# A change to a kernel

A Trainium2 kernel in raw Bass. Each change is traced through the code before it is run; then its result is given, and at the end why.

## The inputs

From the reference program:

~~~python
kernel_name = 'mk_xattn_ffn_d4_seqx_r8_0bc476'
~~~

The reference program's inputs, by name, type and shape:

~~~text
x: float32 [8, 128, 512]
ctx_4096: float32 [8, 128, 512]
mask_BxSxS2_bk0: bool [8, 128, 128]
mask_Bx1x4096_ff1: float32 [8, 1, 512]
mask_1x1xSxS2_ff0: float32 [1, 1, 128, 128]
L0_xattn_position_bias: float32 [32, 128, 128]
L0_xattn_ln_weight: float32 [512]
L0_xattn_w_q: float32 [4096, 512]
L0_xattn_w_k: float32 [4096, 512]
L0_xattn_w_v: float32 [4096, 512]
L0_xattn_w_out: float32 [512, 4096]
L0_ffn_w1: float32 [1376, 512]
L0_ffn_w3: float32 [1376, 512]
L0_ffn_w2: float32 [512, 1376]
L0_ffn_lora_A1: float32 [16, 512]
L0_ffn_lora_B1: float32 [1376, 16]
L0_ffn_lora_A3: float32 [16, 512]
L0_ffn_lora_B3: float32 [1376, 16]
L0_ffn_lora_A2: float32 [16, 1376]
L0_ffn_lora_B2: float32 [512, 16]
L1_xattn_Wq: float32 [64, 128]
L1_xattn_bq: float32 [64]
L1_xattn_Wk: float32 [64, 128]
L1_xattn_bk: float32 [64]
L1_xattn_Wv: float32 [64, 128]
L1_xattn_bv: float32 [64]
L1_xattn_Wo: float32 [128, 64]
L1_xattn_bo: float32 [128]
L1_ffn_c1_w: float32 [16, 512]
L1_ffn_c2_w: float32 [1792, 16]
L1_ffn_w1: float32 [1792, 512]
L1_ffn_w2t: float32 [1792, 512]
L2_xattn_Wq: float32 [4096, 512]
L2_xattn_Wk: float32 [1024, 512]
L2_xattn_Wv: float32 [1024, 512]
L2_xattn_Wo: float32 [512, 4096]
L2_xattn_q_norm_w: float32 [128]
L2_xattn_k_norm_w: float32 [128]
L2_ffn_W_base: float32 [512, 512]
L2_ffn_b_base: float32 [512]
L2_ffn_W_router: float32 [8, 512]
L2_ffn_A: float32 [8, 16, 512]
L2_ffn_B: float32 [8, 512, 16]
L3_xattn_Wq: float32 [512, 4096]
L3_xattn_bq: float32 [4096]
L3_xattn_Wkv: float32 [512, 2048]
L3_xattn_bkv: float32 [2048]
L3_xattn_Wo: float32 [4096, 512]
L3_xattn_bo: float32 [512]
L3_ffn_inter_w: float32 [512, 2048]
L3_ffn_inter_b: float32 [2048]
L3_ffn_output_w: float32 [2048, 512]
L3_ffn_output_b: float32 [512]
~~~

## The kernel

This version passes the check below. Parts that the changes do not touch are left out, as marked.

~~~python
from contextlib import ExitStack
import numpy as np
import concourse.bass as bass
from concourse import mybir
F32 = mybir.dt.float32
F32R = mybir.dt.float32r
I32 = mybir.dt.int32
U8 = mybir.dt.uint8
ALU = mybir.AluOpType
ACT = mybir.ActivationFunctionType
AX = mybir.AxisListType
P = 128
B = 8
S = 128
D = 512
DC = D // P
T = B * S
HALF = T // 2
BH = B // 2
# ... lines 20 to 22 left out
NPAIR = NH // 2
EPS = 1e-5
# ... lines 25 to 28 left out
C_IDENT = 0
C_ONES = 128
C_HEADS = 256
C_ZERO = 264
# ... lines 33 to 36 left out
V_LNW, V_BQ3, V_BK3, V_BV3, V_QN, V_KN, V_BI = 0, 4, 36, 44, 52, 53, 57
V_BQ1, V_BK1, V_BV1 = 89, 91, 93
V_COUNT = 94
def wait(engine, semaphore, value):
    if isinstance(value, int) and value <= 0:
        return
    engine.wait_ge(semaphore, value)
# ... lines 44 to 46 left out
        self.before = before
        self.after = dict(before)
# ... lines 49 to 52 left out
    def wait(self, engine, name, n):
        if isinstance(n, int) and n <= 0:
            return
        engine.wait_ge(self.semaphores[name], n + self.before.get(name, 0))
class Attention:
    def __init__(self, layer, stage, semaphores, before):
        self.layer = layer
        self.scale = float(P) ** -0.5
        self.stage = stage
        self.own_kv = layer == 0
        self.normed = layer == 2
        self.first = self.OWN_FIRST if self.own_kv else self.SHARED_FIRST
# ... lines 65 to 67 left out
        self.ring = 4 if self.own_kv else 5
# ... lines 69 to 74 left out
        totals = dict(split=self.tiles * NG, high_w=self.tiles * NG, sfull=units, rowmax=units if layer == 3 else 0, negmax=units,
                      exps=units, rinv=units, pready=units, tfull=turns, tfree=turns, pv=units, high=units,
                      low=units, outfull=B * NPAIR, added=B * NPAIR, sfree=units if layer != 3 else 0,
# ... lines 78 to 84 left out
            totals["landed", i] = 16 * self.tiles // self.ring * NG
        self.events = Events(semaphores, before, totals)
# ... lines 87 to 108 left out
    def slot(self, g, j, what):
        per, at = self.place(g, j, what)
        return at % self.ring
    def landing(self, g, j, what):
        per, at = self.place(g, j, what)
        return (per // self.ring) * g + (at // self.ring + 1)
# ... lines 115 to 137 left out
class FeedForward:
    def __init__(self, name, stage, kind, chunks, semaphores, before, small=(), row=None):
        self.name, self.stage, self.kind, self.chunks, self.row = name, stage, kind, chunks, row
        self.low_rank = kind != "gelu"
        self.what = ["in", "in2", "out"] if kind == "silu" else ["in", "out"]
        self.ring = 2 * len(self.what)
        n, halves, pre = chunks, 2 * chunks, int(self.low_rank)
# ... lines 145 to 158 left out
        self.events = Events(semaphores, before, totals)
# ... lines 160 to 180 left out
def mixture(sem):
    names = ("a_landed w_landed b_landed a_split w_split a_high w_high full copied route routed expd weighted "
             "turned high outfull added").split()
    return {n: sem(f"M2_{n}") for n in names}
def build(nc, ins, out):
    with ExitStack() as ctx:
# ... lines 187 to 190 left out
        def sem(name):
            return ctx.enter_context(nc.semaphore(name))
        x = sb("x", [P, B, D])
        ctxT = sb("ctxT", [P, 2, DC, T], F32R)
        with nc.sbuf_tensor("spread1", [P, 8 * T], F32) as spread1:
            pass
        xnT = sb("xnT", [P, 2, DC, T], F32R)
# ... lines 198 to 200 left out
        w_in = sb("w_in", [P, 2, 2, D], F32R)
        w_kv = sb("w_kv", [P, 2, 2, D], F32R)
        w_out = sb("w_out", [P, 4, 2, D], F32R)
        sq = sb("sq", [P, T])
        ring = sb("ring", [P, 6, D])
        big = sb("big", [P, 4, T])
# ... lines 207 to 209 left out
        ptbuf = sb("ptbuf", [P, 2, 512])
        mask_bytes = sb("mask_bytes", [P, T // 4], I32)
        maskadd = sb("maskadd", [P, B, S])
# ... lines 213 to 215 left out
        vecs = sb("vecs", [P, V_COUNT])
        kqn = sb("kqn", [P, 1])
        live = sb("live", [P, B])
        stats = sb("stats", [P, B, 6])
        moments = sb("moments", [P, B, 2])
        rstd = sb("rstd", [P, B])
        rrms = sb("rrms", [P, B])
        nw_v = sb("nw_v", [P, B])
        nw_t = sb("nw_t", [P, B])
# ... lines 225 to 241 left out
        with nc.sbuf_tensor("low_a2", [P, 11 * 96], F32R) as low_a2, nc.sbuf_tensor("low_b2", [96, D], F32R) as low_b2:
            pass
        spare = sb("spare", [P, 2 * T])
        wk3 = sb("wk3", [P, 192])
        kraw, diagonals = spare[:, 0:T], spare[:, T:2 * T]
        ident = consts[:, C_IDENT:C_IDENT + P]
        ones = consts[:, C_ONES:C_ONES + P]
        zeros512 = consts[:, C_ZERO:C_ZERO + 1].broadcast_to([P, 512])
# ... lines 250 to 253 left out
        outp = [bank(f"outp{i}") for i in range(2)]
        x_landed = [sem(f"x_landed{i}") for i in range(2)]
        consts_landed = sem("consts_landed")
        mask_landed = sem("mask_landed")
        ctx_landed = [sem(f"ctx_landed{i}") for i in range(4)]
        ctx_high = sem("ctx_high")
        ctx_split = sem("ctx_split")
# ... lines 261 to 268 stand in the diff
        flat = big[:, :, :].rearrange("p a n -> p (a n)")
        attention_sems = {n: sem("A_" + n if isinstance(n, str) else f"A_{n[0]}{n[1]}") for n in Attention.NAMES}
        ffn_sems = {n: sem("F_" + n if isinstance(n, str) else f"F_{n[0]}{n[1]}") for n in FeedForward.NAMES}
        LA = {0: Attention(0, 0, attention_sems, {})}
        LA[2] = Attention(2, 4, attention_sems, LA[0].events.after)
        LA[3] = Attention(3, 6, attention_sems, LA[2].events.after)
        a2_raw, b2_raw = sq[:, 0:11 * 16], sq[0:96, 11 * 16:11 * 16 + D]
        F0 = FeedForward("F0", 1, "silu", 11, ffn_sems, {}, small=[(a2_raw, ins["F0_a2"]), (b2_raw, ins["F0_b2"])])
        c2 = factors1[0:16, 0:14 * P]
        F1 = FeedForward("F1", 3, "pick", 14, ffn_sems, F0.events.after,
                         small=[(c2, ins["F1_c2"])])
        F3 = FeedForward("F3", 7, "gelu", 16, ffn_sems, F1.events.after, row=2)
        L1 = small_attention(sem)
        M2 = mixture(sem)
# ... lines 283 to 287 left out
        LA[0].before = LA[3].before = None
        F0.before, F1.before, LA[2].before, F3.before = (last_uses(A) for A in (LA[0], F0, F1, LA[3]))
# ... lines 290 to 292 left out
        def pe_matmuls(pe, bank_ap, w_ap, rhs, chunks=DC, first=True, last=True):
            for c in range(chunks):
                for n, (a, b) in enumerate(PASSES):
                    mm = pe.matmul(bank_ap, w_ap(a, c), rhs(b, c), start=first and c == 0 and n == 0,
# ... lines 297 to 301 left out
        def pe_out(pe, b, slots, last=True):
            for n, s in enumerate(slots):
                mm = pe_matmuls(pe, outp[b % 2][:, :], lambda a, c: acts[:, s, a, b * S:(b + 1) * S],
                                lambda a, c: w_out[:, s, a, :], chunks=1, first=n == 0,
                                last=last and n == len(slots) - 1)
            return mm
        def dve_rsqrt(dve, y, arg, tmp, shifted, newton, calls):
            base = calls * 9
            dve.tensor_scalar(tmp.bitcast(I32), arg.bitcast(I32), 1, None, ALU.logical_shift_right).then_inc(shifted, 1)
            dve.wait_ge(shifted, calls * 2 + 1)
            dve.tensor_scalar(y.bitcast(I32), tmp.bitcast(I32), -1.0, float(RSQRT_MAGIC), ALU.mult,
                              ALU.add).then_inc(shifted, 1)
            dve.wait_ge(shifted, calls * 2 + 2)
            for n in range(3):
                dve.tensor_tensor(tmp, y, arg, ALU.mult).then_inc(newton, 1)
                dve.wait_ge(newton, base + (3 * n + 1))
                dve.scalar_tensor_tensor(tmp, tmp, -0.5, y, ALU.mult, ALU.mult).then_inc(newton, 1)
                dve.wait_ge(newton, base + (3 * n + 2))
                dve.scalar_tensor_tensor(y, tmp, 1.5, y, ALU.add, ALU.mult).then_inc(newton, 1)
                dve.wait_ge(newton, base + (3 * n + 3))
        probs = (tbuf, pbuf)
# ... lines 323 to 334 stand in the diff
        def dve_ln_rstd(dve, n, half):
            cols = slice(half * BH, half * BH + BH)
            dve.wait_ge(ln_moments, 8 * n + half * BH + BH)
            dve.tensor_scalar(nw_v[:, cols], moments[:, cols, 1], EPS, None, ALU.add).then_inc(ln_rstd, 1)
# ... lines 339 to 368 stand in the diff
            if b >= 4:
                pe.wait_ge(ln_low, 8 * m + b - 3)
            for c in range(DC):
                mm = pe.transpose(ln_banks[b % 4][:, c * P:(c + 1) * P], normed[b % 4][:, c * P:(c + 1) * P], ident)
            mm.then_inc(ln_full, 1)
        def act_ln_high(act, n, b):
# ... lines 375 to 400 stand in the diff
            pe.wait_ge(ln_low, 8 * ln_no(A.stage) + BH * (half + 1))
            pe_project(pe, w_kv, 1, xnT, half).then_inc(A.events["pfull", half], 1)
        def take_low_rank(act, A, half):
            A.events.wait(act, ("pfull", half), 1)
            if A.kind == "silu":
                act.activation(low_in[:, half * HALF:(half + 1) * HALF], proj[half][:, :], ACT.Copy, scale=2.0)\
                   .then_inc(A.events["pfree", half], 1)
                return
            act.activation(big[0:48, 0, half * HALF:(half + 1) * HALF], proj[half][0:48, :], ACT.Copy).then_inc(A.events["pfree", half], 1)
        def take_low_part(dve, A, half):
            A.events.wait(dve, ("pfree", half), 1)
            cols = slice(half * HALF, (half + 1) * HALF)
            for rows in (slice(32, 64), slice(96, 128)):
                dve.scalar_tensor_tensor(low_in[rows, cols], proj[half][rows, :], 2.0, low_in[rows, cols].bitcast(F32),
# ... lines 415 to 422 stand in the diff
            for F in (F0, F1):
                if F.stage == n:
# ... lines 425 to 432 stand in the diff
                for b in range(4, B):
                    pe_ln_turn(pe, n, b)
        def first_take(engine, on_act, n, what):
            for A in LA.values():
                if A.stage == n:
                    take_projection(engine, on_act, A, 0, 0, what)
        def act_tail(act, n):
            if n not in LN_STAGES:
                return
            for b in range(BH):
                act_ln_high(act, n, b)
            for what in "kv":
                first_take(act, True, n, what)
            for F in (F0, F1):
                if F.stage == n:
                    take_low_rank(act, F, 0)
            for b in range(BH, B):
# ... lines 450 to 459 stand in the diff
                if b == early:
                    dve_ln_rstd(dve, n, 0)
                    if turned:
                        dve_ln_norm(dve, n, 0)
                        dve_ln_norm(dve, n, 1)
                elif b == early + 1 and turned:
                    dve_ln_norm(dve, n, 2)
                    dve_ln_norm(dve, n, 3)
                elif b >= B - 2 and turned:
                    dve_ln_low(dve, n, b - (B - 2))
            if n > 7:
                return
            for b in range(2, BH if turned else 2):
                dve_ln_low(dve, n, b)
            dve_ln_rstd(dve, n, 1)
            if turned:
                for what, b in (("k", 4), ("v", 6)):
                    dve_ln_norm(dve, n, b)
                    dve_ln_norm(dve, n, b + 1)
                    first_take(dve, False, n, what)
                for b in range(4, B):
                    dve_ln_low(dve, n, b)
        def attention_sp(sp, A):
            m = A.events
            wk, wv, wq, wo = (ins[f"L{A.layer}_{k}"] for k in ("wk", "wv", "wq", "wo"))
            def load(g, j, what):
                h = GH * g + j
                if A.layer == 0 and what == "k":
                    m.wait(sp, "masked", 2 * h - 2)
                    sp.dma_start(biasbuf[:, j % 2, :],
                                 ins["position_bias"][bass.ds(h, 1)].rearrange("a p n -> (a p) n"))\
                      .then_inc(m["bias_landed", j % 2], 16)
                n = g if what in "kv" and not A.own_kv else h
                slot = A.slot(g, j, what)
                m.wait(sp, "split", A.tile(g, j, what) - (A.ring - 1))
                sp.dma_start(ring[:, slot, :], {"k": wk, "v": wv, "q": wq, "o": wo}[what][bass.ds(n, 1)]
                             .rearrange("a p n -> (a p) n")).then_inc(m["landed", slot], 16)
# ... lines 497 to 504 stand in the diff
            group(NG - 1)
        def attention_pool(pool, A):
            m = A.events
# ... lines 508 to 515 stand in the diff
            def split_q(g, j):
                if A.layer == 3 and isinstance(g, int) and g == 0 and j == 0:
                    pool.wait_ge(M2["full"], B)
                if not (isinstance(g, int) and g == 0 and j < 2):
                    before = (g, j - 2) if j >= 2 else (g - 1, j + 2)
                    m.wait(pool, ("pfull", 1), A.projection(*before, "q") + 1)
                split(g, j, "q", w_in, j % 2)
            def split_o(g, j):
                if not (isinstance(g, int) and g == 0):
                    m.wait(pool, "outfull", B * (2 * g + (j // 2 - 1)))
                elif j == 0:
                    wait_before(pool, A, out=True)
                    if A.layer == 3:
                        LA[2].events.wait(pool, "outfull", B * NPAIR)
                split(g, j, "o", w_out, j)
            def split_kv(g, j, what):
                if A.own_kv:
                    if not (isinstance(g, int) and g == 0 and j < 2):
# ... lines 534 to 551 left out
            if A.layer == 3:
                LA[2].events.wait(pool, ("pfull", 1), LA[2].projections * NG)
# ... lines 554 to 565 left out
        def needed(A, g, j):
# ... lines 567 to 574 left out
            if A.normed:
                return found + ([(g + 1, 0, "k")] if j == 1 else [(g + 1, 0, "v")] if j == GH - 1 else [])
            return [(g + 1, 0, "k")] + found if j == 2 else found + ([(g + 1, 0, "v")] if j == GH - 1 else [])
        def turned_for_sums(A, g, j):
            return [new for new in needed(A, g, j) if A.normed and new[2] != "v"]
        def last_sums(g, j):
            return 5 * g + (2, 3, 4 if is_last_group(g) else 5, 6)[j]
        def spreads(A, g, j):
            return A.normed and j == 2 and not is_last_group(g)
        def new_values(A, g, j):
            return A.new_kv((j + 1) % GH) and not (isinstance(g, int) and g == NG - 1 and j == GH - 1)
        def pending(A, g, j):
            if isinstance(g, int) and g == 0 and j < 2:
                return g, 0, [[]] * 5
            at = (g, 0) if j >= 2 else (g - 1, 1)
            if j % 2 == 0:
                return (*at, [[0], [1], [2], [3], [4]] if A.own_kv else [[0, 1], [2], [3], [4], []])
            return (*at, [[], [5], [6], [7], []] if A.new_kv((j + 1) % GH) else [[5], [6], [7], [], []])
        def newton_calls(g, j):
# ... lines 594 to 607 stand in the diff
                if what == "q" and isinstance(g, int) and g == 0 and j == 0:
                    pe.wait_ge(ln_low, 8 * ln_no(A.stage) + BH * (half + 1))
                pe_project(pe, w, slot, act, half).then_inc(m["pfull", half], 1)
        def attention_pe(pe, A):
            m = A.events
            unit = lambda g, j, half: 2 * (GH * g + j) + half
            project = lambda g, j, what, squares=None: project_head(pe, A, g, j, what, squares)
            def use_turn(n):
                m.wait(pe, "tfree", n)
            def turn_values(g, j, half):
                use_turn(A.turn(g, j, f"V{half}"))
                if half == 0:
                    k = A.projection(*after(g, j), "v") if not (isinstance(g, int) and g < 0) else 1
                    for i in range(2):
                        m.wait(pe, ("pfree", i), k + 1)
                for b in range(BH):
                    mm = pe.transpose(turn[:, b * P:(b + 1) * P], vT[:, (half * BH + b) * S:(half * BH + b + 1) * S], ident)
                mm.then_inc(m["tfull"], 1)
            def turn_for_sums(g, j, what, taken):
                c = rms_call(g, j, what)
                src = kraw if what == "k" else qT
                for half in range(2):
# ... lines 630 to 633 left out
                    for b in range(BH):
                        t = slice((half * BH + b) * S, (half * BH + b + 1) * S)
                        mm = pe.transpose(proj[half][:, b * P:(b + 1) * P], src[:, t], ident)
                    mm.then_inc(m["qturned"], 1)
            def spread(g, j, g2, half):
# ... lines 639 to 641 left out
                for b in range(half * BH, (half + 1) * BH):
                    mm = pe.matmul(turn[:, (b % BH) * P:(b % BH + 1) * P], ones, diagonals[:, b * P:(b + 1) * P],
                                   start=True, stop=True)
                mm.then_inc(m["tfull"], 1)
            def out_product(g, pair, bs):
                p = 2 * g + pair
                if bs[0] == 0:
                    m.wait(pe, "low", 4 * (p + 1))
                    m.wait(pe, "split", A.tile(g, 2 * pair + 1, "o") + 1)
# ... lines 651 to 653 left out
            def scores(g, j):
                for half in range(2):
# ... lines 656 to 661 left out
                    for b in range(BH):
                        t = slice((half * BH + b) * S, (half * BH + b + 1) * S)
                        mm = pe.matmul(score[half][:, b * P:(b + 1) * P], qT[:, t], kT[:, t], start=True, stop=True)
                    mm.then_inc(m["sfull"], 1)
            def step(g, j):
# ... lines 667 to 675 left out
                for half in range(2):
# ... lines 677 to 679 left out
                    for b in range(BH):
                        mm = pe.transpose(turn[:, b * P:(b + 1) * P], probs[j % 2][:, half, b * P:(b + 1) * P], ident)
                    mm.then_inc(m["tfull"], 1)
                    out_at(1 + half)
                    m.wait(pe, "tfree", n + 1)
                    m.wait(pe, "low", unit(g, j, half))
                    if A.normed and half == 0:
                        m.wait(pe, "newton", 9 * newton_calls(g, j))
                    for b in range(BH):
                        mm = pe.matmul(heado[:, b * P:(b + 1) * P], v[:, (half * BH + b) * S:(half * BH + b + 1) * S],
# ... lines 690 to 735 left out
        def take_projection(engine, on_act, A, g, j, what):
            m = A.events
            half = 0 if on_act else 1
            m.wait(engine, ("pfull", half), A.projection(g, j, what) + 1)
            dst = {"k": kraw if A.normed else kT, "v": vT, "q": qT}[what][:, half * HALF:(half + 1) * HALF]
            bias = None
            if A.layer == 3:
                base, n = {"k": (V_BK3, g), "v": (V_BV3, g), "q": (V_BQ3, GH * g + j)}[what]
                bias = vecs[:, bass.ds(base + n, 1)]
            copy_projection(engine, on_act, dst, proj[half][:, :], bias).then_inc(m["pfree", half], 1)
        def take_values(engine, on_act, A, g, j):
# ... lines 747 to 749 left out
            dst = v[:, half * HALF:(half + 1) * HALF]
            copy_projection(engine, on_act, dst, turn[:, :], None).then_inc(m["tfree"], 1)
        def attention_act(act, A):
# ... lines 753 to 763 left out
            def exps(g, j, half):
                u = 2 * (GH * g + j) + half
                dst = probs[j % 2][:, half, :]
                src = score[half] if A.layer == 3 else dst
                scale = A.scale if A.layer == 3 else 1.0
                m.wait(act, "negmax", u + 1)
                for b in range(BH):
                    a = act.activation(dst[:, b * P:(b + 1) * P], src[:, b * P:(b + 1) * P], ACT.Exp,
                                       bias=negmax[:, half, b:b + 1], scale=scale,
                                       accum_out=rowsum[:, half, b:b + 1])
                a.then_inc(m["exps"], 1)
            def step(g, j):
# ... lines 776 to 782 left out
                for half in range(2):
                    u = 2 * (GH * g + j) + half
                    m.wait(act, "tfull", A.turn(g, j, f"T{half}") + 1)
                    act.activation(ptbuf[:, half, :], turn[:, :], ACT.Copy).then_inc(m["tfree"], 1)
                    m.wait(act, "pv", u + 1)
                    act.activation(acts[:, j, 0, half * HALF:(half + 1) * HALF], heado[:, :], ACT.Copy)\
                       .then_inc(m["high"], 1)
# ... lines 790 to 796 left out
            if A.normed:
                sum_squares(0, 0, "k")
            take_projection(act, True, A, 0, 0, "q")
            if A.normed:
                sum_squares(0, 0, "q")
            take_values(act, True, A, -1, 3)
            exps(0, 0, 0)
            if A.own_kv:
# ... lines 805 to 810 stand in the diff
            with act.Fori(1, NG - 1) as g:
                group(g)
            group(NG - 1)
            for F in (F0, F3):
                if F.stage == A.stage + 1:
                    ffn_act_first(act, F)
            act_tail(act, A.stage + 1)
        def prepare_low_b(dve, j):
            pieces = ((sq[:, :], slice(0, T)), (ring[:, 4, 0:11 * P - T], slice(T, 11 * P)))
            i = j % 2
            rows, others = slice(64 * i, 64 * i + 64), slice(64 - 64 * i, 128 - 64 * i)
            if j < 2:
                dve.wait_ge(b_landed, 32)
                dve.memset(low_b[others, i, :].bitcast(F32), 0.0).then_inc(b_high, 1)
                for raw, cols in pieces:
                    dve.tensor_copy(low_b[rows, i, cols], raw[rows, :]).then_inc(b_high, 1)
                return
            dve.wait_ge(b_high, 6)
            for raw, cols in pieces:
# ... lines 830 to 832 left out
        def attention_dve(dve, A):
            m = A.events
            def scores(g, j, half):
# ... lines 836 to 839 left out
                src = blocks(score[half][:, :])
                if A.layer == 0:
# ... lines 842 to 847 left out
                    dve.tensor_tensor(t, t, maskadd[:, half * BH:(half + 1) * BH, :], ALU.add).then_inc(m["masked"], 1)
                    m.wait(dve, "masked", u + 1)
                    src = t
                elif A.layer == 2:
# ... lines 852 to 857 left out
                    src = blocks(probs[j % 2][:, half, :])
                if A.layer != 3:
                    dve.tensor_reduce(negmax[:, half, 0:BH], src, AX.X, ALU.max, negate=True).then_inc(m["negmax"], 1)
                    return
                dve.tensor_reduce(rowmax[:, half, 0:BH], src, AX.X, ALU.max).then_inc(m["rowmax"], 1)
# ... lines 863 to 865 left out
            def normalise(g, j, half):
# ... lines 867 to 870 left out
                if A.layer == 0:
                    dve.tensor_tensor(rinv[:, half, 0:BH], rinv[:, half, 0:BH], live[:, half * BH:(half + 1) * BH],
                                      ALU.mult).then_inc(m["rlive"], 1)
# ... lines 874 to 877 left out
            def rms(g, j, what, lows=0):
                m.wait(dve, "low", lows)
                c = rms_call(g, j, what)
                dst = rk if what == "k" else rq
                m.wait(dve, "squared", 2 * c + 2)
                scratch = score[0] if what == "k" else heado
                mean, work = scratch[:, 0:B], scratch[:, B:2 * B]
                dve.tensor_scalar(mean, sumsq[:, :], 1.0 / P, EPS, ALU.mult, ALU.add).then_inc(m["meaned"], 1)
                m.wait(dve, "meaned", c + 1)
                dve_rsqrt(dve, dst[:, :], mean, work, m["shifted"], m["newton"], c)
            def make_diagonals():
                for b in range(B):
                    a = dve.tensor_scalar(diagonals[:, b * P:(b + 1) * P], ident, rk[:, b:b + 1], None, ALU.mult)
                a.then_inc(m["diag"], 1)
            def norm_keys(g, j, g2, half):
                cols = slice(half * HALF, (half + 1) * HALF)
                m.wait(dve, "tfull", A.turn(g, j, f"B{half}") + 1)
                m.wait(dve, ("pfree", half), A.projection(g2, 0, "k") + 1)
# ... lines 896 to 901 stand in the diff
            def step(g, j):
                out_g, pair, at_place = pending(A, g, j)
                def add_at(place):
                    for b in at_place[place]:
                        add(2 * out_g + pair, b)
                ahead = scored(g, j)
                for half in range(2) if ahead else ():
                    scores(*ahead, half)
                for n in needed(A, g, j):
                    take_projection(dve, False, A, *n)
                if spreads(A, g, j):
                    rms(g + 1, 0, "k")
# ... lines 914 to 916 left out
                for half in range(2):
                    add_at(1 + half)
                    u = 2 * (GH * g + j) + half
                    m.wait(dve, "high", u + 1)
                    cols = slice(half * HALF, (half + 1) * HALF)
                    dve.tensor_tensor(acts[:, j, 1, cols], heado[:, :], acts[:, j, 0, cols].bitcast(F32), ALU.subtract)\
                       .then_inc(m["low"], 1)
# ... lines 924 to 941 left out
            if A.normed:
                dve.wait_ge(ln_low, 8 * ln_no(A.stage) + B)
# ... lines 944 to 978 left out
        def ffn_sp(sp, A):
            m = A.events
            if A.low_rank:
                sp.dma_start(brow[:, :], ins[f"{A.name}_pre"]).then_inc(m["pre_landed"], 16)
                for dst, src in A.small:
                    sp.dma_start(dst, src).then_inc(m["small_landed"], 16)
            def chunks(g, js):
                for j in js:
                    c = GH * g + j
                    for k, what in enumerate(A.what):
                        n = A.tile(g, j, k)
                        slot = (len(A.what) * j + k) % A.ring
# ... lines 991 to 994 left out
        def ffn_pool_tiles(pool, A, g, j):
            m = A.events
            for k, what in enumerate(A.what):
                r = (len(A.what) * j + k) % A.ring
                dst = {"in": w_in[:, j % 2], "in2": w_kv[:, j % 2], "out": w_out[:, j]}[what]
                m.wait(pool, "high_w", A.tile(g, j, k) + 1)
# ... lines 1001 to 1043 left out
        def ffn_pe(pe, A):
            m = A.events
            pre = int(A.low_rank)
            low = big[0:48, 0, :]
            def second_low(g, j):
                c = GH * g + j
                for half in range(2):
# ... lines 1051 to 1053 left out
                    for k in range(2):
                        mm = pe.matmul(ln_banks[half][0:96, :], low_a2[:, c * 96:(c + 1) * 96],
# ... lines 1056 to 1058 left out
            def out_product(p, slots, bs, last):
                if bs[0] == 0:
                    m.wait(pe, "low", 4 * p + 2 * len(slots))
                    m.wait(pe, "split", A.out_tile(p, slots))
                for b in bs:
                    m.wait(pe, "added", B * p + (b - 1))
                    more = last and A.kind == "silu"
                    mm = pe_out(pe, b, slots, last=not more)
                    if more:
# ... lines 1068 to 1070 left out
                        mm = pe.matmul(outp[b % 2][:, :], low_in[0:96, b * S:(b + 1) * S], low_b2[:, :], start=False, stop=True)
                    mm.then_inc(m["outfull"], 1)
            def chunks(g, js):
                for j in js:
                    c = GH * g + j
                    first = isinstance(c, int) and c == 0
                    if A.kind == "pick":
                        for half in range(2):
                            if half == 0:
                                m.wait(pe, "equal", 2 * c)
                            for b in range(BH):
                                t = half * BH + b
                                mm = pe.matmul(score[half][:, b * P:(b + 1) * P], low[0:16, t * S:(t + 1) * S],
                                               c2[:, bass.ds(P * c, P)], start=True, stop=True)
                            mm.then_inc(m["sfull"], 1)
                    m.wait(pe, "split", A.tile(g, j, 0) + 1)
# ... lines 1087 to 1100 left out
                        m.wait(pe, "split", A.tile(g, j, 1) + 1)
# ... lines 1102 to 1551 left out
        def l1_dve(dve, add_of):
# ... lines 1553 to 1590 left out
            def normalise(b, half):
                dve.wait_ge(m["inverted"], PATCH * b + 2 * half + 2)
                cols = slice(2 * half * P, 2 * (half + 1) * P)
# ... lines 1594 to 1646 left out
            def add(b):
# ... lines 1648 to 1653 left out
        HL = ER + EXPERTS
# ... lines 1655 to 1660 left out
            LA[2].events.wait(sp, "split", LA[2].tiles * NG)
# ... lines 1662 to 1683 left out
        def m2_pe(pe):
            m = M2
            pe.wait_ge(m["a_split"], 1)
            for b in range(B):
                pe.wait_ge(ln_low, 8 * ln_no(5) + b + 1)
                wait(pe, m["copied"], b - 1)
                mm = pe_matmuls(pe, proj[b % 2][:, 0:HL], lambda a, c: xnT[:, a, c, b * S:(b + 1) * S],
                                lambda a, c: w_low[:, c, a, :])
                mm.then_inc(m["full"], 1)
# ... lines 1693 to 1697 left out
            def turn_weighted(b):
                wait(pe, m["high"], b - 1)
                pe.transpose(proj[b % 2][:, 0:P], hl[:, b, 0:ER], ident).then_inc(m["turned"], 1)
            def product(b):
# ... lines 1702 to 1705 left out
                pe.wait_ge(m["high"], b + 1)
# ... lines 1707 to 1710 left out
            pe.wait_ge(m["b_landed"], 16)
# ... lines 1712 to 1714 left out
        def m2_act(act):
# ... lines 1716 to 1718 left out
            for b in range(B):
                act.wait_ge(m["turned"], b + 1)
                wait(act, m["outfull"], b - 1)
                act.activation(ptbuf[:, b % 2, 0:P], proj[b % 2][:, 0:P], ACT.Copy).then_inc(m["high"], 1)
            act_tail(act, 6)
        def m2_dve(dve):
            m = M2
            for b in range(B):
                dve.wait_ge(m["full"], b + 1)
# ... lines 1728 to 1737 left out
            dve.tensor_tensor(tbuf[:, 1, :].rearrange("p (b n) -> p b n", b=B), tbuf[:, 1, :].rearrange("p (b n) -> p b n", b=B),
                              less, ALU.mult).then_inc(m["route"], 1)
            dve.wait_ge(m["route"], 3)
            dve.tensor_tensor(tbuf[:, 0, :], tbuf[:, 0, :], tbuf[:, 1, :], ALU.add).then_inc(m["route"], 1)
# ... lines 1742 to 1745 left out
            dve.tensor_reduce(rt[0], wide[0], AX.X, ALU.add).then_inc(m["route"], 1)
            dve.wait_ge(m["route"], 7)
            dve.wait_ge(m["expd"], 1)
            dve.scalar_tensor_tensor(rt[2], rt[0], 1.5, rt[1], ALU.is_lt, ALU.mult).then_inc(m["routed"], 1)
            dve.wait_ge(m["routed"], 1)
            dve.tensor_reduce(rowmax[:, 1, :], rt[2], AX.X, ALU.add).then_inc(m["routed"], 1)
# ... lines 1752 to 1754 left out
            dve.scalar_tensor_tensor(rt[3], rt[2], 2.0, rinv[:, 0, :].unsqueeze(2).broadcast_to([P, B, EXPERTS]),
                                     ALU.mult, ALU.mult).then_inc(m["routed"], 1)
            dve.wait_ge(m["routed"], 4)
            act_hl = hl[:, :, 0:ER].rearrange("p b (e r) -> p b e r", e=EXPERTS)
            dve.tensor_tensor(act_hl, act_hl, rt[3].unsqueeze(3).broadcast_to([P, B, EXPERTS, RANK]), ALU.mult)\
               .then_inc(m["weighted"], 1)
            add_row(dve, 0)
            def add(b):
                dve.wait_ge(m["outfull"], b + 1)
# ... lines 1764 to 1799 stand in the diff
            dve.tensor_reduce(live[:, :], maskadd[:, :, :], AX.X, ALU.max).then_inc(mask_made, 1)
            dve.wait_ge(mask_made, 2)
            dve.tensor_scalar(live[:, :], live[:, :], -1.0, None, ALU.is_gt).then_inc(mask_made, 1)
            dve.wait_ge(mask_made, 3)
        def finish_sp(sp):
            for b in range(B):
                F3.events.wait(sp, "added", B * (F3.chunks // 2 - 1) + b + 1)
                sp.dma_start(out[:, b, :], x[:, b, :]).then_inc(out_landed, 16)
            sp.wait_ge(out_landed, 16 * B)
        block = ctx.enter_context(nc.Block())
# ... lines 1810 to 1817 stand in the diff
            LA[0].events.wait(sp, "pv", 2 * NH)
            ffn_sp(sp, F0)
            l1_sp(sp)
            ffn_sp(sp, F1)
            F1.events.wait(sp, "split", 2 * F1.chunks)
            sp.dma_start(maskadd[:, 0, :], ins["mask2"]).then_inc(mask_landed, 16)
            attention_sp(sp, LA[2])
# ... lines 1825 to 1827 left out
            attention_sp(sp, LA[3])
            row_sp(sp, 2, "F3_bias")
            LA[3].events.wait(sp, "split", LA[3].tiles * NG)
# ... lines 1831 to 1833 left out
        def _(pool):
            start_pool(pool)
            attention_pool(pool, LA[0])
# ... lines 1837 to 1841 left out
            ffn_pool(pool, F1)
            attention_pool(pool, LA[2])
            m2_pool(pool)
            attention_pool(pool, LA[3])
            ffn_pool_first(pool, F3)
            ffn_pool(pool, F3)
# ... lines 1848 to 1854 stand in the diff
            ffn_pe(pe, F1)
            attention_pe(pe, LA[2])
            m2_pe(pe)
            attention_pe(pe, LA[3])
            ffn_pe(pe, F3)
        @block.scalar
# ... lines 1861 to 1867 stand in the diff
            ffn_act(act, F1)
            attention_act(act, LA[2])
            m2_act(act)
            attention_act(act, LA[3])
            ffn_act(act, F3)
        @block.vector
        def _(dve):
            start_dve(dve)
            attention_dve(dve, LA[0])
            ffn_dve(dve, F0)
            ffn_dve(dve, F1)
            dve.wait_ge(mask_landed, 32)
            attention_dve(dve, LA[2])
            m2_dve(dve)
            attention_dve(dve, LA[3])
# ... lines 1883 to 1901 left out
def layout(inputs):
# ... lines 1903 to 1908 left out
    vecs = np.zeros((P, V_COUNT), np.float32)
# ... lines 1910 to 1914 left out
    for at, name in ((V_BQ1, "bq"), (V_BK1, "bk")):
        for s in range(2):
            vecs[:96, at + s] = np.tile(i[f"L1_xattn_{name}"][32 * s:32 * s + 32], 3)
# ... lines 1918 to 1958 left out
def kernel(**inputs):
# ... lines 1960 to 1963 left out
    ins = {k: nc.dram_tensor(f"in_{k}", a.shape, mybir.dt.from_np(a.dtype), kind="ExternalInput").ap()
# ... lines 1965 to 1969 left out
~~~

## The check

Each version is built for the chip and then run in the instruction-level simulator with its race detector on. The run must end, and the outputs must be finite and agree with the reference within bounds. A version can fail by a data race, a semaphore race, a deadlock, NaN or inf, wrong values, a read of memory that it has not written, or a refusal by the build. The simulator fills memory that was never written with NaN and refuses most reads of bytes that still belong to an earlier tile.

## Change 1, to the kernel above

~~~diff
--- before.py
+++ after.py
@@ -261,8 +261,8 @@
         mask_made = sem("mask_made")
         b_landed, b_high, b_split = sem("b_landed"), sem("b_high"), sem("b_split")
         kqn_made = sem("kqn_made")
-        ln_stats, ln_moments, ln_shifted, ln_newton, ln_rstd, ln_normed, ln_full, ln_high, ln_low, ln_rms, ln_kept = (
-            sem(f"ln_{n}") for n in "stats moments shifted newton rstd normed full high low rms kept".split())
+        ln_stats, ln_moments, ln_shifted, ln_newton, ln_rstd, ln_normed, ln_full, ln_high, ln_low, ln_rms, ln_scales, ln_kept = (
+            sem(f"ln_{n}") for n in "stats moments shifted newton rstd normed full high low rms scales kept".split())
         out_landed = sem("out_landed")
         row_landed = sem("row_landed")
         row_added = sem("row_added")
@@ -323,12 +323,13 @@
         normed = [tbuf[:, 0, :], tbuf[:, 1, :], pbuf[:, 0, :], pbuf[:, 1, :]]
         ln_banks = [turn, heado] + score
         ln_calls = [0]
+        first_normed = normed + [ptbuf[:, 0, :], ptbuf[:, 1, :]] + \
+            [maskadd[:, BH * i:BH * i + BH, :].rearrange("p b n -> p (b n)") for i in range(2)]
+        first_banks = ln_banks + outp
         LN_STAGES = [0, 1, 3, 4, 5, 6, 7]
         def ln_no(n):
             return LN_STAGES.index(n)
         def dve_ln_stats(dve, n, b):
-            if n == 0 and b % BH == 0:
-                dve.wait_ge(x_landed[b // BH], 16)
             dve.bn_stats(stats[:, b, :], x[:, b, :]).then_inc(ln_stats, 1)
             dve.wait_ge(ln_stats, 8 * n + b + 1)
             dve.bn_aggr(moments[:, b, :], stats[:, b, :]).then_inc(ln_moments, 1)
@@ -339,30 +340,13 @@
             dve.wait_ge(ln_rstd, 2 * n + half + 1)
             dve_rsqrt(dve, rstd[:, cols], nw_v[:, cols], nw_t[:, cols], ln_shifted, ln_newton, ln_calls[0])
             ln_calls[0] += 1
-            if n == 0:
-                dve.scalar_tensor_tensor(rrms[:, cols], rstd[:, cols], 1.0, rstd[:, cols], ALU.mult,
-                                         ALU.mult).then_inc(ln_rms, 1)
-                dve.wait_ge(ln_rms, 3 * half + 1)
-                dve.tensor_tensor(rrms[:, cols], rrms[:, cols], moments[:, cols, 1], ALU.mult).then_inc(ln_rms, 1)
-                dve.wait_ge(ln_rms, 3 * half + 2)
-                dve.tensor_scalar(nw_v[:, cols], rrms[:, cols], EPS, None, ALU.add).then_inc(ln_rms, 1)
-                dve.wait_ge(ln_rms, 3 * half + 3)
-                dve_rsqrt(dve, rrms[:, cols], nw_v[:, cols], nw_t[:, cols], ln_shifted, ln_newton, ln_calls[0])
-                ln_calls[0] += 1
         def dve_ln_norm(dve, n, b):
             m = ln_no(n)
             out_ap = normed[b % 4]
             if b >= 4:
                 dve.wait_ge(ln_full, 8 * m + b - 3)
             norm = dve.tensor_scalar(out_ap, x[:, b, :], moments[:, b, 0:1], rstd[:, b:b + 1], ALU.subtract, ALU.mult)
-            if n == 0:
-                norm.then_inc(ln_kept, 1)
-                dve.wait_ge(ln_kept, 2 * b + 1)
-                dve.tensor_tensor(x[:, b, :], x[:, b, :], out_ap, ALU.add).then_inc(ln_kept, 1)
-                dve.wait_ge(ln_kept, 2 * b + 2)
-                dve.tensor_scalar(out_ap, out_ap, rrms[:, b:b + 1], None, ALU.mult).then_inc(ln_normed, 1)
-            else:
-                norm.then_inc(ln_normed, 1)
+            norm.then_inc(ln_normed, 1)
         def pe_ln_turn(pe, n, b):
             m = ln_no(n)
             pe.wait_ge(ln_normed, 8 * m + b + 1)
@@ -375,26 +359,13 @@
             m = ln_no(n)
             act.wait_ge(ln_full, 8 * m + b + 1)
             src = ln_banks[b % 4][:, :].rearrange("p (c t) -> p c t", c=DC)
-            if n == 0:
-                for c in range(DC):
-                    a = act.activation(xnT[:, 0, c, b * S:(b + 1) * S], src[:, c, :], ACT.Copy,
-                                       scale=vecs[:, V_LNW + c:V_LNW + c + 1])
-            else:
-                a = act.activation(xnT[:, 0, :, b * S:(b + 1) * S], src, ACT.Copy)
-            a.then_inc(ln_high, 1)
+            act.activation(xnT[:, 0, :, b * S:(b + 1) * S], src, ACT.Copy).then_inc(ln_high, 1)
         def dve_ln_low(dve, n, b):
             m = ln_no(n)
             dve.wait_ge(ln_high, 8 * m + b + 1)
             src = ln_banks[b % 4][:, :].rearrange("p (c t) -> p c t", c=DC)
-            if n == 0:
-                for c in range(DC):
-                    a = dve.scalar_tensor_tensor(xnT[:, 1, c, b * S:(b + 1) * S], src[:, c, :],
-                                                 vecs[:, V_LNW + c:V_LNW + c + 1],
-                                                 xnT[:, 0, c, b * S:(b + 1) * S].bitcast(F32), ALU.mult, ALU.subtract)
-            else:
-                a = dve.tensor_tensor(xnT[:, 1, :, b * S:(b + 1) * S], src, xnT[:, 0, :, b * S:(b + 1) * S].bitcast(F32),
-                                      ALU.subtract)
-            a.then_inc(ln_low, 1)
+            dve.tensor_tensor(xnT[:, 1, :, b * S:(b + 1) * S], src, xnT[:, 0, :, b * S:(b + 1) * S].bitcast(F32),
+                              ALU.subtract).then_inc(ln_low, 1)
         def low_rank_product(pe, A, half):
             if half == 0:
                 A.events.wait(pe, "pre_split", 2)
@@ -415,8 +386,7 @@
                                          ALU.mult, ALU.subtract).then_inc(A.events["low_low"], 1)
         def pe_tail(pe, n, out_of):
             for b in range(B):
-                if out_of:
-                    out_of(b)
+                out_of(b)
                 if n in LN_STAGES and b >= B - 2:
                     for k in range(2):
                         pe_ln_turn(pe, n, 2 * (b - (B - 2)) + k)
@@ -425,8 +395,6 @@
                     low_rank_product(pe, F, 0)
             for A in LA.values():
                 if A.stage == n:
-                    if n == 0:
-                        pe.wait_ge(ctx_split, 8)
                     for what in "kv":
                         project_head(pe, A, 0, 0, what)
             if n in LN_STAGES:
@@ -450,10 +418,9 @@
                 act_ln_high(act, n, b)
         def dve_tail(dve, n, add_of):
             turned = n in LN_STAGES
-            early = BH if add_of else BH - 1
+            early = BH
             for b in range(B):
-                if add_of:
-                    add_of(b)
+                add_of(b)
                 if n > 7:
                     continue
                 dve_ln_stats(dve, n, b)
@@ -497,8 +464,13 @@
             def group(n):
                 for what, ahead, j in A.block(n):
                     load(n + ahead, j, what)
-            for what, _, j in A.first:
+            for n, (what, _, j) in enumerate(A.first):
                 load(0, j, what)
+                if A.own_kv and n == 2:
+                    sp.dma_start(mask_bytes[:, :], ins["mask0"]).then_inc(mask_landed, 16)
+            if A.own_kv:
+                sp.dma_start(sq[:, :], ins["F0_b"][:, 0:T]).then_inc(b_landed, 16)
+                sp.dma_start(ring[:, 4, 0:11 * P - T], ins["F0_b"][:, T:11 * P]).then_inc(b_landed, 16)
             group(0)
             with sp.Fori(1, NG - 1) as g:
                 group(g)
@@ -508,8 +480,9 @@
             def split(g, j, what, dst, slot):
                 n = A.tile(g, j, what)
                 r = A.slot(g, j, what)
-                m.wait(pool, ("landed", r), 16 * A.landing(g, j, what))
-                pool.tensor_tensor(dst[:, slot, 0, :], ring[:, r, :], zeros512, ALU.add).then_inc(m["high_w"], 1)
+                if not (A.own_kv and isinstance(g, int) and g == 0 and (what, 0, j) in A.first[:3]):
+                    m.wait(pool, ("landed", r), 16 * A.landing(g, j, what))
+                    pool.tensor_tensor(dst[:, slot, 0, :], ring[:, r, :], zeros512, ALU.add).then_inc(m["high_w"], 1)
                 m.wait(pool, "high_w", n + 1)
                 pool.tensor_tensor(dst[:, slot, 1, :], ring[:, r, :], dst[:, slot, 0, :].bitcast(F32),
                                    ALU.subtract).then_inc(m["split"], 1)
@@ -594,14 +567,14 @@
             return 5 * g + (3, 4, 5, 7)[j] if not is_last_group(g) else 5 * g + (3, 4, 5, 5)[j]
         def rms_call(g, j, what):
             return 5 * g + (0 if what == "k" else j + 1)
-        def project_head(pe, A, g, j, what, squares=None):
+        def project_head(pe, A, g, j, what, squares=None, halves=(0, 1)):
             m = A.events
             n = A.projection(g, j, what)
             w, slot, act = {"k": (w_kv, 0, ctxT), "v": (w_kv, 1, ctxT), "q": (w_in, j % 2, xnT)}[what]
             if A.own_kv and what != "q" and j % 2:
                 w = w_kv2
             m.wait(pe, "split", A.tile(g, j, what) + 1)
-            for half in range(2):
+            for half in halves:
                 m.wait(pe, ("pfree", half), n)
                 if A.normed and squares is not None:
                     m.wait(pe, "squared", 2 * squares + (half + 1))
@@ -805,6 +778,11 @@
                 take_projection(act, True, A, 0, 1, "k")
             take_projection(act, True, A, 0, 1, "q")
             exps(0, 0, 1)
+            if A.own_kv:
+                act.wait_ge(ln_scales, 3)
+                for b in range(B):
+                    act.activation(x[:, b, :], x[:, b, :], ACT.Identity, bias=nw_t[:, b:b + 1], scale=nw_v[:, b:b + 1])\
+                       .then_inc(ln_kept, 1)
             if A.normed:
                 sum_squares(0, 1, "q")
             group(0)
@@ -896,6 +874,8 @@
                 dve.scalar_tensor_tensor(kT[:, cols], kraw[:, cols], kqn[:, 0:1], turn[:, :], ALU.mult, ALU.mult)\
                    .then_inc(m["tfree"], 1)
             def add(p, b):
+                if A.own_kv and isinstance(p, int) and p == 0:
+                    dve.wait_ge(ln_kept, b + 1)
                 m.wait(dve, "added", B * p + (b - B + 1))
                 m.wait(dve, "outfull", B * p + (b + 1))
                 dve.tensor_tensor(x[:, b, :], x[:, b, :], outp[b % 2][:, :], ALU.add).then_inc(m["added"], 1)
@@ -1764,36 +1744,105 @@
                 dve.tensor_tensor(x[:, b, :], x[:, b, :], outp[b % 2][:, :], ALU.add).then_inc(m["added"], 1)
                 dve.wait_ge(m["added"], b + 1)
             dve_tail(dve, 6, add)
+        def ctx_cols(n):
+            return slice((n % 2) * HALF, (n % 2 + 1) * HALF)
         def start_sp(sp):
             sp.dma_start(consts[:, :], ins["consts"]).then_inc(consts_landed, 16)
             sp.dma_start(vecs[:, :], ins["vecs"]).then_inc(consts_landed, 16)
+            for n in range(2):
+                sp.dma_start(x[:, 4 * n:4 * n + 4, :], ins["x"][:, 4 * n:4 * n + 4, :]).then_inc(x_landed[n], 16)
+            for n in range(4):
+                sp.dma_start(big[:, n, :], ins["ctxT"][:, n, :]).then_inc(ctx_landed[n], 16)
+        def start_pe(pe):
+            A = LA[0]
+            def turn_first(b):
+                pe.wait_ge(ln_normed, b + 1)
+                if b >= 6:
+                    pe.wait_ge(ln_low, b - 5)
+                for c in range(DC):
+                    mm = pe.transpose(first_banks[b % 6][:, c * P:(c + 1) * P], first_normed[b][:, c * P:(c + 1) * P], ident)
+                mm.then_inc(ln_full, 1)
+            turn_first(0)
+            turn_first(1)
+            pe.wait_ge(ctx_split, 8)
+            project_head(pe, A, 0, 0, "k", halves=[0])
+            for b in range(2, 6):
+                turn_first(b)
+            project_head(pe, A, 0, 0, "k", halves=[1])
+            for b in range(6, 8):
+                turn_first(b)
+            project_head(pe, A, 0, 0, "v")
+        def start_act(act):
+            A = LA[0]
+            def high_first(b):
+                act.wait_ge(ln_full, b + 1)
+                for c in range(DC):
+                    a = act.activation(xnT[:, 0, c, b * S:(b + 1) * S], first_banks[b % 6][:, c * P:(c + 1) * P], ACT.Copy,
+                                       scale=vecs[:, V_LNW + c:V_LNW + c + 1])
+                a.then_inc(ln_high, 1)
             for n in range(8):
-                if n % 4 == 0:
-                    sp.dma_start(x[:, n:n + 4, :], ins["x"][:, n:n + 4, :]).then_inc(x_landed[n // 4], 16)
-                if n == 4:
-                    sp.dma_start(mask_bytes[:, :], ins["mask0"]).then_inc(mask_landed, 16)
-                if n >= 4:
-                    sp.wait_ge(ctx_split, n - 3)
-                sp.dma_start(ring[:, n % 4, :], ins["ctxT"][:, n // 2, (n % 2) * HALF:(n % 2 + 1) * HALF])\
-                  .then_inc(ctx_landed[n % 4], 16)
-            sp.wait_ge(ctx_split, 8)
-        def start_act(act):
-            for n in range(8):
-                cols = slice((n % 2) * HALF, (n % 2 + 1) * HALF)
-                act.wait_ge(ctx_landed[n % 4], 16 * (n // 4 + 1))
-                act.activation(ctxT[:, 0, n // 2, cols], ring[:, n % 4, :], ACT.Copy).then_inc(ctx_high, 1)
+                act.wait_ge(ctx_landed[n // 2], 16)
+                act.activation(ctxT[:, 0, n // 2, ctx_cols(n)], big[:, n // 2, ctx_cols(n)], ACT.Copy).then_inc(ctx_high, 1)
+            for r, dst in enumerate((w_kv[:, 0, 0, :], w_kv[:, 1, 0, :], w_in[:, 0, 0, :])):
+                A.events.wait(act, ("landed", r), 16)
+                act.activation(dst, ring[:, r, :], ACT.Copy).then_inc(A.events["high_w"], 1)
+            for b in range(4):
+                high_first(b)
+            take_projection(act, True, A, 0, 0, "k")
+            for b in range(4, 7):
+                high_first(b)
+            take_projection(act, True, A, 0, 0, "v")
+            high_first(7)
         def start_pool(pool):
             pool.wait_ge(consts_landed, 32)
             for n in range(8):
-                cols = slice((n % 2) * HALF, (n % 2 + 1) * HALF)
                 pool.wait_ge(ctx_high, n + 1)
-                pool.tensor_tensor(ctxT[:, 1, n // 2, cols], ring[:, n % 4, :],
-                                   ctxT[:, 0, n // 2, cols].bitcast(F32), ALU.subtract).then_inc(ctx_split, 1)
+                pool.tensor_tensor(ctxT[:, 1, n // 2, ctx_cols(n)], big[:, n // 2, ctx_cols(n)],
+                                   ctxT[:, 0, n // 2, ctx_cols(n)].bitcast(F32), ALU.subtract).then_inc(ctx_split, 1)
         def start_dve(dve):
             dve.wait_ge(consts_landed, 32)
             dve.scalar_tensor_tensor(kqn[:, :], vecs[:, V_QN:V_QN + 1], LA[2].scale, vecs[:, V_KN:V_KN + 1], ALU.mult,
                                      ALU.mult).then_inc(kqn_made, 1)
-            dve_tail(dve, 0, None)
+            for b in range(B):
+                if b % BH == 0:
+                    dve.wait_ge(x_landed[b // BH], 16)
+                dve_ln_stats(dve, 0, b)
+            mean, var = moments[:, :, 0], moments[:, :, 1]
+            arg, work = outp[0][:, 0:B], outp[0][:, B:2 * B]
+            dve.wait_ge(ln_moments, B)
+            dve.tensor_scalar(arg, var, EPS, None, ALU.add).then_inc(ln_rstd, 2)
+            dve.wait_ge(ln_rstd, 2)
+            dve_rsqrt(dve, rstd[:, :], arg, work, ln_shifted, ln_newton, 0)
+            dve.tensor_tensor(work, rstd[:, :], rstd[:, :], ALU.mult).then_inc(ln_rms, 1)
+            dve.wait_ge(ln_rms, 1)
+            dve.tensor_tensor(work, work, var, ALU.mult).then_inc(ln_rms, 1)
+            dve.wait_ge(ln_rms, 2)
+            dve.tensor_scalar(arg, work, EPS, None, ALU.add).then_inc(ln_rms, 1)
+            dve.wait_ge(ln_rms, 3)
+            dve_rsqrt(dve, rrms[:, :], arg, work, ln_shifted, ln_newton, 1)
+            dve.tensor_tensor(rrms[:, :], rrms[:, :], rstd[:, :], ALU.mult).then_inc(ln_scales, 1)
+            dve.wait_ge(ln_scales, 1)
+            for b in range(B):
+                dve.tensor_scalar(first_normed[b], x[:, b, :], moments[:, b, 0:1], rrms[:, b:b + 1], ALU.subtract, ALU.mult)\
+                   .then_inc(ln_normed, 1)
+            keep, shift = nw_v, nw_t
+            dve.tensor_scalar(keep[:, :], rstd[:, :], 1.0, None, ALU.add).then_inc(ln_scales, 1)
+            dve.scalar_tensor_tensor(shift[:, :], rstd[:, :], -1.0, mean, ALU.mult, ALU.mult).then_inc(ln_scales, 1)
+            ln_calls[0] = 2
+            def low_first(b):
+                dve.wait_ge(ln_high, b + 1)
+                for c in range(DC):
+                    a = dve.scalar_tensor_tensor(xnT[:, 1, c, b * S:(b + 1) * S], first_banks[b % 6][:, c * P:(c + 1) * P],
+                                                 vecs[:, V_LNW + c:V_LNW + c + 1],
+                                                 xnT[:, 0, c, b * S:(b + 1) * S].bitcast(F32), ALU.mult, ALU.subtract)
+                a.then_inc(ln_low, 1)
+            for b in range(3):
+                low_first(b)
+            take_projection(dve, False, LA[0], 0, 0, "k")
+            for b in range(3, 7):
+                low_first(b)
+            take_projection(dve, False, LA[0], 0, 0, "v")
+            low_first(7)
             dve.wait_ge(mask_landed, 16)
             dve.tensor_scalar(maskadd[:, :, :].rearrange("p b n -> p (b n)"), mask_bytes[:, :].bitcast(U8), -1.0, MASKED, ALU.add, ALU.mult).then_inc(mask_made, 1)
             dve.wait_ge(mask_made, 1)
@@ -1810,8 +1859,6 @@
         @block.sync
         def _(sp):
             start_sp(sp)
-            sp.dma_start(sq[:, :], ins["F0_b"][:, 0:T]).then_inc(b_landed, 16)
-            sp.dma_start(ring[:, 4, 0:11 * P - T], ins["F0_b"][:, T:11 * P]).then_inc(b_landed, 16)
             attention_sp(sp, LA[0])
             sp.wait_ge(b_split, 4)
             LA[0].events.wait(sp, "split", LA[0].tiles * NG)
@@ -1848,7 +1895,7 @@
         @block.tensor
         def _(pe):
             pe.wait_ge(consts_landed, 32)
-            pe_tail(pe, 0, None)
+            start_pe(pe)
             attention_pe(pe, LA[0])
             ffn_pe(pe, F0)
             l1_pe(pe)
@@ -1861,7 +1908,6 @@
         def _(act):
             act.wait_ge(consts_landed, 32)
             start_act(act)
-            act_tail(act, 0)
             attention_act(act, LA[0])
             ffn_act(act, F0)
             l1_act(act)
~~~

### Trace

1. The hunks, in order.
   - `ln_scales` is a new semaphore.
   - `first_normed` gathers eight 512-column buffers: tbuf, pbuf, ptbuf, maskadd. `first_banks` gathers six banks: turn, heado, both score, both outp.
   - The `n == 0` branches of the norm, high and low helpers go, as do the `None` tails.
   - `attention_sp` now issues mask0 after its third load, and F0_b after its first loads.
   - `split` skips the high half for three tiles.
   - `project_head` gains `halves`.
   - ACT rewrites x in place in `attention_act`. `add` waits on `ln_kept`.
   - `start_sp`, `start_pe`, `start_act` and `start_dve` are new or rewritten. Context lands in `big`.

2. Context. The question is whether `big` is read before it lands. ACT waits `ctx_landed[n // 2]` at 16, and each of the four semaphores gets one DMA, so a full 16 means landed. Pool waits `ctx_high` n+1 before it reads the same columns and the high half. PE waits `ctx_split` 8. SP no longer waits on `ctx_split`. Its ring loads no longer share storage with the context, so that wait protected only the old use of ring. The declaration of `biasbuf` is left out. Nothing printed places it in `big`.

3. First weights. SP loads tiles 0, 1, 2 with `split` waits of -3, -2, -1, so none blocks; the bias wait for h=0 is -2. ACT waits `("landed", r)` 16 and writes w_kv slot 0, w_kv slot 1 and w_in slot 0, which are the destinations of k, v, q. `OWN_FIRST` and `place` are left out; the order k, v, q is what the three destinations presuppose. Pool then waits `high_w` 1, 2, 3, fed by ACT alone. Pool's own first increment takes it to 4, after it waited for 3. No wait can be met by a mixture. Slot reuse by SP waits on `split`, which follows both the ACT read and the pool read.

4. Statistics. `dve_ln_stats` runs 8 times after `x_landed`. `ln_moments` reaches 8 and is waited. The add of EPS increments `ln_rstd` by 2, so the total after stage 0 is 2. Stage 1 then waits 2*1+0+1 = 3, which is right. The Trainium skill says compute semaphores increment by 1. The `rlive`-style increments here are all 1 except this one, and no printed line forbids 2. The wait is for 2, so the value is consistent.

5. PSUM scratch. `arg, work` lie in outp[0], columns 0 to 15. The operand pairs are (y SBUF, arg PSUM), (tmp PSUM, y SBUF) and (work PSUM, var SBUF). The Trainium skill states that VectorE may take at most one tensor input from PSUM, and no instruction has two. All writes are 4-byte. `rms` already calls the same helper with PSUM mean and work. Calls 0 and 1 use bases 0 and 9, and `ln_calls[0] = 2` continues at 18. Each dependent step is waited: `ln_rms` 1, 2, 3, then the newton waits, then `ln_scales` 1.

6. Can PE overwrite the scratch in outp[0] early? Its first write there is turn b=4, after `ln_normed` 5. The norm ops come after the last newton wait, so the scratch is dead. Closed.

7. Bank reuse. Turns 0 to 5 use six fresh banks. Turn 6 takes bank 0 after `ln_low` 1, and turn 7 bank 1 after `ln_low` 2. `low_first(b)` waits `ln_high` b+1, so both readers are finished. ACT and DVE never read one bank together, because DVE starts a bank only after ACT's increment on it.

8. Does the start deadlock?
   - PE: turns 0, 1, k half 0, turns 2 to 5, k half 1, turns 6, 7, v.
   - ACT: 8 context copies, 3 weights, high 0 to 3, take k0, high 4 to 6, take v0, high 7.
   - DVE: norms, low 0 to 2, take k1, low 3 to 6, take v1, low 7.
   - Turn 6 needs low 0, which needs high 0, which needs turn 0. High 6 needs turn 6. Take k1 needs k half 1, which comes before turn 6 on PE. Low 3 to 6 need high 6, which ACT reaches before take v0. Projection v needs `pfree` 1 on both halves, given by take k0 and take k1. Take v0 needs turn 7, thus `ln_low` 2, which DVE gives before take k1. Low 7 needs high 7, after v half 0. No cycle appears.

9. After the start, the first `turn` write of attention has `tfree` wait 0. Bank turn last held b=6, read by low 6. `turn_values(-1, 3, 0)` waits `pfree` k+1 = 2 on both halves. DVE's second `pfree` comes from take v1, after low 6 in its strict FIFO. Heado held b=7, and the q projection of half 1 waits `ln_low` 8 before scores can exist. Closed.

10. maskadd. Norms 6 and 7 are written there and read by PE. DVE rewrites maskadd after `low_first(7)`, hence after `ln_high` 8 and `ln_full` 8. ptbuf, tbuf and pbuf are refilled only after attention scores, again behind `ln_full`. The mask DMA follows the third load, which blocks on nothing, so DVE's `mask_landed` 16 is met. mask2 brings 32 far later.

11. Residual. Old x became x + (x-mean)*rstd. New x is x*(1+rstd) - rstd*mean, the same value. The normed value uses rrms*rstd, also the same. Who still reads x when ACT rewrites it? ACT has passed `ln_full` 8, hence `ln_normed` 8, and it waits `ln_scales` 3, after both `keep` and `shift`. The first readers afterwards are the adds of p = 0, an int in group 0 steps 2 and 3, each behind `ln_kept` b+1. ACT issues them before `group(0)`, so no cycle forms. nw_v and nw_t are next written in stage 1, after those adds.

12. F0_b. sq and ring slot 4 lie outside LA[0]'s four slots. The two DMAs raise `b_landed` to 32, and `prepare_low_b` waits 32. SP reaches them after its first loads. Later totals agree: `ln_normed`, `ln_full`, `ln_high` and `ln_low` each rise by 8 in stage 0.

13. Forecast. No printed line yields a fault. The riskiest access is ACT's in-place rewrite of x, closed by `act.wait_ge(ln_scales, 3)` and by `dve.wait_ge(ln_kept, b + 1)`. Residual doubt rests on the unseen tile order and the unseen placement of `biasbuf`. A pass is expected.

Verdict before the run: it passes the check (chance of passing: 82 in 100).

### Result

The version passed the check. It also gave the right result on a Trainium2 chip.

## Why change 1 passed

A near version failed with a semaphore race:

~~~text
SemaphoreRace: Activation (I-12182) waits for semaphore $104 ctx_landed0 >= 16, which can be met by SP (I-56) (incremented it to 16) and also by SP (I-60) (incremented it to 32): on hardware the wait may pass after either.
~~~

From that version to this one:

~~~diff
--- before.py
+++ after.py
@@ -1752,6 +1752,6 @@
             for n in range(2):
                 sp.dma_start(x[:, 4 * n:4 * n + 4, :], ins["x"][:, 4 * n:4 * n + 4, :]).then_inc(x_landed[n], 16)
-            for n in range(8):
-                sp.dma_start(big[:, n // 2, ctx_cols(n)], ins["ctxT"][:, n // 2, ctx_cols(n)]).then_inc(ctx_landed[n % 4], 16)
+            for n in range(4):
+                sp.dma_start(big[:, n, :], ins["ctxT"][:, n, :]).then_inc(ctx_landed[n], 16)
         def start_pe(pe):
             A = LA[0]
@@ -1782,5 +1782,5 @@
                 a.then_inc(ln_high, 1)
             for n in range(8):
-                act.wait_ge(ctx_landed[n % 4], 16 * (n // 4 + 1))
+                act.wait_ge(ctx_landed[n // 2], 16)
                 act.activation(ctxT[:, 0, n // 2, ctx_cols(n)], big[:, n // 2, ctx_cols(n)], ACT.Copy).then_inc(ctx_high, 1)
             for r, dst in enumerate((w_kv[:, 0, 0, :], w_kv[:, 1, 0, :], w_in[:, 0, 0, :])):
~~~

The place most easily broken is the landing of the context. Each `ctx_landed` semaphore now gets one DMA, `sp.dma_start(big[:, n, :], ...).then_inc(ctx_landed[n], 16)`, for four DMAs on four semaphores. ACT waits `ctx_landed[n // 2]` at 16 before both of its column halves, so only one increment can meet the wait.

The near version issued eight half-size DMAs on `ctx_landed[n % 4]`: n = 0 and n = 4 both raised `ctx_landed0`, with no wait between them. The message names that pair, SP I-56 and I-60, and says that Activation's wait for 16 may pass after either.

The rule comes from the message. The DMA skill page agrees: two DMAs in flight on one semaphore can fill the count before the first has landed, hence one semaphore per in-flight slot.

The kernel before the change also used `ctx_landed[n % 4]`. There SP ran `sp.wait_ge(ctx_split, n - 3)` before the load of n >= 4, so the first load of that semaphore had been consumed before the second was issued. The change removes that wait, and the single use of each semaphore replaces it.

The trace in hindsight. Step 2 decided it: "each of the four semaphores gets one DMA". The same step is false where it says "that wait protected only the old use of ring": `sp.wait_ge(ctx_split, n - 3)` also kept the two increments of each `ctx_landed[n % 4]` apart, which is what the near version lost. These recounts hold: `ln_rstd` 2 then 3, `ln_scales` 3, outp[0] first turned at b = 4. Step 3 rested on the left-out `OWN_FIRST` and `place`, step 2 on the left-out declaration of `biasbuf`; the pass settles both doubts for this kernel, and the increment by 2 in step 4.

To carry over. When a change removes the waits between DMAs that reuse a semaphore, check that each increment a wait does not count is ordered after that wait or after the increments it counts, or that the wait counts all of them, as the wait for `consts_landed` at 32 does.
